# A change to a kernel

A Trainium2 kernel in raw Bass. Each change is traced through the code before it is run; then its result is given, and at the end why.

## The inputs

From the reference program:

~~~python
kernel_name = 'mk_macaron_d1_jaxref_r8_d026f2'
~~~

The reference program's inputs, by name, type and shape:

~~~text
L0_attn_x: float32 [16, 256, 128]
L0_attn_Wq: float32 [128, 128]
L0_attn_Wk: float32 [128, 128]
L0_attn_Wv: float32 [128, 128]
L0_attn_Wo: float32 [128, 128]
L0_ffn_ln1_scale: float32 [128]
L0_ffn_ln1_shift: float32 [128]
L0_ffn_wq: float32 [128, 128]
L0_ffn_wk: float32 [128, 128]
L0_ffn_wv: float32 [128, 128]
L0_ffn_wo: float32 [128, 128]
L0_ffn_bo: float32 [128]
L0_ffn_ln2_scale: float32 [128]
L0_ffn_ln2_shift: float32 [128]
L0_ffn_gate_w: float32 [128, 8]
L0_ffn_w1: float32 [8, 128, 256]
L0_ffn_w2: float32 [8, 128, 256]
L0_ffn_w3: float32 [8, 256, 128]
~~~

## The kernel

This version passes the check below. Parts that the changes do not touch are left out, as marked.

~~~python
from contextlib import ExitStack
import concourse.bass as bass
from concourse import mybir
F32 = mybir.dt.float32
F16 = mybir.dt.float16
BF16 = mybir.dt.bfloat16
U32 = mybir.dt.uint32
ALU = mybir.AluOpType
ACT = mybir.ActivationFunctionType
AX = mybir.AxisListType
P = 128
B = 16
T = 2
NT = B * T
H = 16
HD = P // H
G = 4
S = G
GH = H // G
LOADS = 16 * 5
VC = 2 * HD + 1
E = 8
HID = 256
# ... lines 24 to 29 stand in the diff
        self.eng, self.sem, self.base, self.n = eng, sem, base, 0
    def link(self, ins):
        ins.then_inc(self.sem, 1)
        self.n += 1
        self.eng.wait_ge(self.sem, self.base + self.n)
    def end(self, n):
        assert self.n == n, (self.n, n)
def tile_at(array, b):
    return array[:, b, :, :]
def build(nc, x, Wq, Wk, Wv, Wo, ln1_s, ln1_b, wq, wk, wv, wo, bo, ln2_s, ln2_b, gate_w, w1, w2, w3, out):
    ctx = ExitStack()
    def sb(name, shape, dt=F32):
        return ctx.enter_context(nc.sbuf_tensor(name, shape, dt))
    with ctx:
        x_all = sb("x_all", [P, B, T, P])
        yb = sb("yb", [P, T, P])
        y2 = sb("y2", [P, T, P])
        h2t_all = sb("h2t_all", [P, NT, P])
        gates = sb("gates", [P, NT, E])
        route = sb("route", [P, NT, E])
        top = sb("top", [P, NT, 8])
        topi = sb("topi", [P, NT, 8], U32)
        topf = sb("topf", [P, NT, 2])
        prob = sb("prob", [P, NT, 3])
        onehot = sb("onehot", [P, NT, E])
# ... lines 55 to 63 left out
        ident16 = sb("ident16", [P, P], F16)
        identb = sb("identb", [P, P], BF16)
        maskb = sb("maskb", [P, GH, P], BF16)
        sel = sb("sel", [P, 2, 2, G, 4, 4, HD], F16)
        iota_e = sb("iota_e", [P, E])
        half = sb("half", [P, NT])
        st = sb("st", [P, NT, 6])
        mv = sb("mv", [P, NT, 2])
        rs = sb("rs", [P, 6, NT])
        st2 = sb("st2", [P, T, 6])
        mv2 = sb("mv2", [P, T, 2])
# ... lines 75 to 83 stand in the diff
        kst = sb("kst", [P, G, T * P], F16)
        qst = sb("qst", [P, G, GH, T * P], F16)
        v_hl = sb("v_hl", [P, T, H, VC], F16)
        negm = sb("negm", [P, 2, T, GH], F16)
        pf = sb("pf", [P, 2, 3, GH, P])
        p_hi = sb("p_hi", [P, 2, 3, GH, P], F16)
        p_lo = sb("p_lo", [P, 2, 3, GH, P], F16)
        pv_sb = sb("pv_sb", [P, T, H, VC])
        rden = sb("rden", [P, T, H])
        num = sb("num", [P, T, H, HD])
        cx = sb("cx", [P, T, P])
# ... lines 95 to 100 stand in the diff
        banks_n = ctx.enter_context(nc.psum_tensor("banks_n", [P, 3, 512], F32))
        banks_t = ctx.enter_context(nc.psum_tensor("banks_t", [P, 3, 512], F32))
        bank_pv = ctx.enter_context(nc.psum_tensor("bank_pv", [P, 512], F32))
        mx = ctx.enter_context(nc.psum_tensor("bank_mx", [P, 512], F32))
# ... lines 105 to 116 stand in the diff
                       **sems(n, of_soft if soft else of_linear)) for n, soft in enumerate((True, False, True))]
# ... lines 118 to 125 stand in the diff
        order = ["b1", "b3", "b6", "b8"]
        def fill_no(ph, b, name):
            per = 4 if ph["soft"] else 2
            return b * per + order.index(name)
        @block.tensor
        def _(pe):
            def fill(ph, b, name):
                if not (isinstance(b, int) and b == 0 and name == "b1"):
                    pe.wait_ge(ph["emptied"], fill_no(ph, b, name))
            def front_turn(ph, b):
                pe.wait_ge(ph["xn_in"], b + 1)
                for t in range(T):
                    ins = nc.tensor.transpose(psum[0][:, t * P:(t + 1) * P], xn[:, t, :], ident[:, :])
                ins.then_inc(ph["turn_done"], 1)
            def front_v(ph, b):
                pe.wait_ge(ph["ht_in"], b + 1)
                if not (isinstance(b, int) and b == 0):
                    pe.wait_ge(ph["v_out"], b)
                for t in range(T):
                    ins = nc.tensor.matmul(psum[1][:, t * P:(t + 1) * P], ht[:, t * P:(t + 1) * P], w_v[ph["w"]][:, :],
                                           start=(t == 0), stop=True, skip_group_check=True)
# ... lines 147 to 187 stand in the diff
                for t in range(T):
                    ins = nc.tensor.transpose(mx[:, t * P:(t + 1) * P], cx[:, t, :], ident[:, :])
                ins.then_inc(ph["filled"], 1)
            def back_wo(ph, b):
                fill(ph, b, "b3")
                for t in range(T):
                    ins = nc.tensor.matmul(mx[:, t * P:(t + 1) * P], cxt[:, t * P:(t + 1) * P], w_o[ph["w"]][:, :],
                                           start=(t == 0), stop=True, skip_group_check=True)
# ... lines 196 to 202 left out
            def back_gate(ph, b):
                fill(ph, b, "b8")
                for t in range(T):
                    ins = nc.tensor.matmul(mx[:, t * E:(t + 1) * E], h2t[:, t * P:(t + 1) * P], gw[:, :],
                                           start=(t == 0), stop=True, skip_group_check=True)
                ins.then_inc(ph["filled"], 1)
# ... lines 209 to 215 stand in the diff
                for j in range(GH):
                    for c, (tq, tk) in enumerate(((0, 0), (1, 1), (1, 0))):
                        ins = nc.tensor.matmul(banks_n[:, c, j * P:(j + 1) * P], qst[:, g, j, tq * P:(tq + 1) * P],
                                               kst[:, g, tk * P:(tk + 1) * P],
                                               start=(c == 2 and j == 0), stop=True, skip_group_check=True)
                ins.then_inc(ph["scored"], 1)
            def turned(ph, b, g):
# ... lines 223 to 229 stand in the diff
                if not (isinstance(b, int) and b == 0 and g < free):
                    pe.wait_ge(ph["exped"], b * S + g + 1 - free)
                for c, (tk, tq) in enumerate(((0, 0), (1, 1), (0, 1))):
                    ins = nc.tensor.matmul(banks[:, c, :], kst[:, g, tk * P:(tk + 1) * P],
                                           qst[:, g, :, tq * P:(tq + 1) * P],
                                           start=True, stop=not ph["soft"], skip_group_check=True)
                    for j in range(GH if ph["soft"] else 0):
                        ins = nc.tensor.matmul(banks_t[:, c, j * P:(j + 1) * P],
                                               negm[:, g % 2, tq, j:j + 1].to_broadcast([P, P]), ident16[:, :],
# ... lines 239 to 245 stand in the diff
                for j in range(GH):
                    h = GH * g + j
                    for tq, blocks in enumerate((((0, 0),), ((0, 2), (1, 1)))):
                        o = (tq * (H // 2) + h % (H // 2)) * VC
                        todo = [(src, tk, c) for tk, c in blocks for src in (p_hi, p_lo)]
                        for i, (src, tk, c) in enumerate(todo):
                            ins = nc.tensor.matmul(bank_pv[:, o:o + VC], src[:, g % 2, c, j, :],
                                                   v_hl[:, tk, h, :], start=(i == 0), stop=(i == len(todo) - 1),
                                                   skip_group_check=True)
                ins.then_inc(ph["pv_done"], 1)
            def next_natural(ph, b, g, last):
                if ph["soft"] and g + 1 < S:
                    natural(ph, b, g + 1)
                elif ph["soft"] and not last:
                    natural(ph, b + 1, 0)
            def iteration(ph, b, place=2, last=False):
                for g in range(S):
                    next_natural(ph, b, g, last)
# ... lines 264 to 267 left out
                    turned(ph, b, g)
# ... lines 269 to 295 left out
            def experts(m):
                K = E * HC
                def down(c, k):
                    e, hc = divmod(k, HC)
                    pe.wait_ge(m["hid_in"], c * K + k + 1)
                    if hc == 0 and not (isinstance(c, int) and c == 0 and e < 2):
                        pe.wait_ge(m["added"], c * E + e - 1)
                    for t in range(CH):
                        ins = nc.tensor.matmul(psum[4 + e % 2][:, t * P:(t + 1) * P],
                                               hid[:, k % 2, t * P:(t + 1) * P], w3s[:, e, hc, :],
                                               start=(hc == 0 and t == 0), stop=(hc == HC - 1), skip_group_check=True)
                    ins.then_inc(m["down_done"], 1)
                def chunk(c, first=False):
                    for k in range(K):
                        e, hc = divmod(k, HC)
                        if not (first and k < 2):
                            pe.wait_ge(m["hid_in"], c * K + k - 1)
                        for w in range(2):
                            ins = nc.tensor.matmul(psum[2 * (k % 2) + w][:, :], w12[:, e, w, hc * P:(hc + 1) * P],
# ... lines 315 to 319 left out
                        elif not first:
                            down(c - 1, K - 1)
                chunk(0, first=True)
                with pe.Fori(1, NT // CH) as c:
                    chunk(c)
                down(NT // CH - 1, K - 1)
            pe.wait_ge(w_in, weights_in)
            pe.wait_ge(consts, 1)
            for n, ph in enumerate(phases):
# ... lines 329 to 364 stand in the diff
                if ph["soft"]:
                    if not (isinstance(b, int) and b == 0 and g < 2):
                        sc.wait_ge(ph["p_lo_in"], b * S + g - 1)
                    nc.scalar.activation(pf[:, g % 2, :, :, :].rearrange(flat),
                                         banks_t[:, :, :].rearrange("p a b -> p (a b)"), ACT.Exp,
                                         scale=HD ** -0.5).then_inc(ph["exped"], 1)
                else:
                    if not (isinstance(b, int) and b == 0 and g < 2):
                        sc.wait_ge(ph["pv_done"], b * S + g - 1)
                    nc.scalar.copy(p_hi[:, g % 2, :, :, :].rearrange(flat),
                                   (banks_t if g % 2 else banks_n)[:, :, :].rearrange("p a b -> p (a b)")).then_inc(ph["p_hi_in"], 1)
            def p_high(ph, b, g):
                if not ph["soft"]:
                    return
                sc.wait_ge(ph["masked"], b * S + g + 1)
                if not (isinstance(b, int) and b == 0 and g < 2):
                    sc.wait_ge(ph["pv_done"], b * S + g - 1)
                flat = "p a b c -> p (a b c)"
                nc.scalar.copy(p_hi[:, g % 2, :, :, :].rearrange(flat), pf[:, g % 2, :, :, :].rearrange(flat))\
                    .then_inc(ph["p_hi_in"], 1)
            def pv_read(ph, b, hf):
                sc.wait_ge(ph["pv_done"], b * S + 2 * (hf + 1))
                nc.scalar.copy(pv_sb[:, :, hf * 8:(hf + 1) * 8, :],
                               bank_pv[:, 0:T * 8 * VC].rearrange("p (t h d) -> p t h d", t=T, h=8))\
                    .then_inc(ph["pv_out"], 1)
            def ctx_turned(ph, b):
                sc.wait_ge(ph["filled"], fill_no(ph, b, "b1") + 1)
                nc.scalar.copy(cxt[:, :], mx[:, 0:T * P]).then_inc(ph["emptied"], 1)
            def h2_turned(ph, b):
                sc.wait_ge(ph["filled"], fill_no(ph, b, "b6") + 1)
# ... lines 395 to 398 left out
            def gates_out(ph, b):
                sc.wait_ge(ph["filled"], fill_no(ph, b, "b8") + 1)
# ... lines 401 to 419 left out
            def attention(ph):
# ... lines 421 to 425 left out
                p_high(ph, B - 1, S - 1)
# ... lines 427 to 434 left out
            def experts(m):
                K = E * HC
                sc.wait_ge(m["route_in"], 1)
                nc.scalar.activation(prob[:, :, 0], prob[:, :, 0], ACT.Exp).then_inc(m["e_in"], 1)
                def chunk(c, first=False):
                    for k in range(K):
                        sc.wait_ge(m["up_done"], c * K + k + 1)
                        if not (first and k < 2):
                            sc.wait_ge(m["hid_in"], c * K + k - 1)
                        nc.scalar.activation(act_s[:, k % 2, :], psum[2 * (k % 2)][:, :], ACT.Silu)\
                            .then_inc(m["silu_in"], 1)
                chunk(0, first=True)
                with sc.Fori(1, NT // CH) as c:
                    chunk(c)
            sc.wait_ge(w_in, weights_in)
            for n, ph in enumerate(phases):
                attention(ph)
                if ph["soft"]:
# ... lines 453 to 467 stand in the diff
                for t in range(T):
                    ins = nc.vector.tensor_scalar(xn[:, t, :], x_all[:, b, t, :], of(mv[:, :, 0], t),
                                                  of(rs[:, 5 if ph["soft"] else 1, :], t), ALU.subtract, ALU.mult)
                ins.then_inc(ph["xn_in"], 1)
            def back_y(ph, b):
                def of(array, t):
                    return array[:, bass.ds(T * b + t, 1)]
                for t in range(T):
                    ins = nc.vector.tensor_scalar(yb[:, t, :], x_all[:, b, t, :], of(mv[:, :, 0], t),
                                                  of(rs[:, 1, :], t), ALU.subtract, ALU.mult)
                ins.then_inc(ph["y_in"], 1)
            def front_ht(ph, b):
                ve.wait_ge(ph["turn_done"], b + 1)
                if ph["soft"]:
                    nc.vector.tensor_scalar(ht[:, :], psum[0][:, 0:T * P], ln[:, 0:1], ln[:, 1:2], ALU.mult, ALU.add)\
                        .then_inc(ph["ht_in"], 1)
                else:
                    nc.vector.tensor_copy(ht[:, :], psum[0][:, 0:T * P]).then_inc(ph["ht_in"], 1)
# ... lines 486 to 536 stand in the diff
                ve.wait_ge(ph["scored"], b * S + g + 1)
                nc.vector.tensor_reduce(negm[:, g % 2, 0, :], banks_n[:, 0, :].rearrange("p (h k) -> p h k", h=GH),
                                        AX.X, ALU.max, negate=True)
                nc.vector.tensor_reduce(negm[:, g % 2, 1, :],
                                        banks_n[:, 1:3, :].rearrange("p c (h k) -> p h c k", h=GH),
                                        AX.XY, ALU.max, negate=True).then_inc(ph["negm_in"], 1)
            def p_low(ph, b, g):
                ve.wait_ge(ph["p_hi_in"], b * S + g + 1)
                flat = "p a b c -> p (a b c)"
                lo, hi = p_lo[:, g % 2, :, :, :].rearrange(flat), p_hi[:, g % 2, :, :, :].rearrange(flat)
                if ph["soft"]:
                    nc.vector.tensor_tensor(lo, pf[:, g % 2, :, :, :].rearrange(flat), hi, ALU.subtract)\
                        .then_inc(ph["p_lo_in"], 1)
                else:
                    nc.vector.tensor_tensor(lo, (banks_t if g % 2 else banks_n)[:, :, :].rearrange("p a b -> p (a b)"), hi, ALU.subtract)\
                        .then_inc(ph["exped"], 1)
            def back_context(ph, b):
                c = Chain(ve, ph["cv_back"], b * ph["back_links"])
                ve.wait_ge(ph["pv_out"], 2 * b + 2)
                if ph["soft"]:
                    c.link(nc.vector.tensor_tensor(num[:, :, :, :], pv_sb[:, :, :, 0:HD], pv_sb[:, :, :, HD + 1:VC],
                                                   ALU.add))
                    c.link(nc.vector.reciprocal(rden[:, :, :], pv_sb[:, :, :, HD]))
                else:
                    c.link(nc.vector.tensor_scalar(rden[:, :, :], pv_sb[:, :, :, HD], 1e-6, None, ALU.max))
                    nc.vector.tensor_tensor(num[:, :, :, :], pv_sb[:, :, :, 0:HD], pv_sb[:, :, :, HD + 1:VC], ALU.add)
                    c.link(nc.vector.reciprocal(rden[:, :, :], rden[:, :, :]))
# ... lines 564 to 566 left out
            def back_add(ph, b):
                ve.wait_ge(ph["filled"], fill_no(ph, b, "b3") + 1)
                src = mx[:, 0:T * P].rearrange("p (t d) -> p t d", t=T)
# ... lines 570 to 575 left out
                ve.wait_ge(ph["y_bias"], b + 1)
                nc.vector.tensor_tensor(y2[:, :, :], src, yb[:, :, :], ALU.add).then_inc(ph["emptied"], 1)
                ve.wait_ge(ph["emptied"], fill_no(ph, b, "b3") + 1)
# ... lines 579 to 583 left out
                nc.vector.scalar_tensor_tensor(x_all[:, b, :, :], y2[:, :, :], 0.5, x_all[:, b, :, :],
                                               ALU.mult, ALU.add).then_inc(ph["x_in"], 1)
                c.end(ph["back_links"])
            def back_norm(ph, b):
                ve.wait_ge(ph["rstd2"], b + 1)
# ... lines 589 to 630 left out
            def experts(ph, m):
                c = Chain(ve, m["chain"], 0)
                ve.wait_ge(ph["emptied"], fill_no(ph, B - 1, "b8") + 1)
                ve.wait_ge(ph["x_in"], B)
# ... lines 635 to 643 left out
                ve.wait_ge(m["e_in"], 1)
# ... lines 645 to 653 left out
                c.link(nc.vector.tensor_tensor(route[:, :, :], route[:, :, :], onehot[:, :, :], ALU.add))
                K = E * HC
                def product(cc, k):
                    ve.wait_ge(m["silu_in"], cc * K + k + 1)
                    if not (isinstance(cc, int) and cc == 0 and k < 2):
                        ve.wait_ge(m["down_done"], cc * K + k - 1)
                    nc.vector.tensor_tensor(hid[:, k % 2, :], psum[2 * (k % 2) + 1][:, :], act_s[:, k % 2, :],
                                            ALU.mult).then_inc(m["hid_in"], 1)
                def add(cc, e):
                    ve.wait_ge(m["down_done"], cc * K + HC * (e + 1))
                    if not (isinstance(cc, int) and cc == 0 and e == 0):
                        ve.wait_ge(m["added"], cc * E + e)
                    for t in range(CH):
                        y = x_all[:, :, :, :].rearrange("p b t d -> p (b t) d")[:, bass.ds(cc * CH + t, 1), :]\
                            .rearrange("p a d -> p (a d)")
                        r = route[:, bass.ds(cc * CH + t, 1), e:e + 1].rearrange("p a b -> p (a b)")
                        ins = nc.vector.scalar_tensor_tensor(y, psum[4 + e % 2][:, t * P:(t + 1) * P], r, y,
                                                             ALU.mult, ALU.add)
                    ins.then_inc(m["added"], 1)
                def chunk(cc, first=False):
                    for k in range(K):
                        product(cc, k)
                        if k >= 2 and k % 2 == 0:
                            add(cc, k // 2 - 1)
                        if k == 0 and not first:
                            add(cc - 1, E - 1)
                chunk(0, first=True)
                with ve.Fori(1, NT // CH) as cc:
# ... lines 682 to 688 stand in the diff
                attention(ph)
                if not ph["soft"]:
                    ve.wait_ge(ph["emptied"], fill_no(ph, B - 1, "b3") + 1)
                if ph["soft"]:
                    experts(ph, mixtures[n // 2])
        @block.gpsimd
        def _(gp):
            pools = sem("pools")
            c = Chain(gp, pools, 0)
            def diag(t, fill=1.0):
                c.link(nc.gpsimd.memset(t, 0.0))
                c.link(nc.gpsimd.affine_select(out=t, in_=t, pattern=[[-1, P]], compare_op=ALU.not_equal, fill=fill,
# ... lines 701 to 704 left out
            c.link(nc.gpsimd.memset(maskb[:, :, :], 0.0))
            c.link(nc.gpsimd.affine_select(out=maskb[:, :, :], in_=maskb[:, :, :], pattern=[[0, GH], [-1, P]],
                                           compare_op=ALU.is_ge, fill=BIG, base=0, channel_multiplier=1))
            c.link(nc.gpsimd.memset(sel[:, :, :, :, :, :, :], 0.0))
            for k, rows in enumerate((((0, 1), (2,)), ((0, 2), (1,)))):
                for part, blocks in enumerate(rows):
                    for r in blocks:
                        at = sel[:, k, part, :, :, r, :]
# ... lines 713 to 736 stand in the diff
                                        ALU.add).then_inc(ph["y_bias"], 1)
            def back_rstd(ph, b):
                c = Chain(gp, ph["cp_back"], b)
                gp.wait_ge(ph["stats2"], b + 1)
                apart(gp)
                c.link(nc.gpsimd.tensor_scalar(rs2[:, 0, :], mv2[:, :, 1], EPS, None, ALU.add))
                nc.gpsimd.tensor_tensor(rs2[:, 1, :], rs2[:, 0, :], half[:, 0:T], ALU.pow).then_inc(ph["rstd2"], 1)
            def causal(ph, b, g):
                def select(src):
                    at = src[:, g % 2, 0:2, :, :].rearrange("p a b c -> p (a b c)")
                    return nc.gpsimd.affine_select(out=at, in_=at, pattern=[[0, 2 * GH], [1, P]],
                                                   compare_op=ALU.is_ge, fill=0.0, base=0, channel_multiplier=-1)
                gp.wait_ge(ph["exped"], b * S + g + 1)
                apart(gp)
                if ph["soft"]:
                    select(pf).then_inc(ph["masked"], 1)
                else:
                    select(p_hi)
                    select(p_lo).then_inc(ph["p_lo_in"], 1)
            def iteration(ph, b, place=2):
                for g in range(S):
                    causal(ph, b, g)
                    if ph["soft"] and g == 0 and place > 1:
                        back_rstd(ph, b - 2)
# ... lines 761 to 767 stand in the diff
                    iteration(ph, b)
                if ph["soft"]:
                    back_rstd(ph, B - 2)
                    back_bias(ph, B - 1)
                    back_rstd(ph, B - 1)
            gp.wait_ge(w_in, weights_in)
            for ph in phases:
# ... lines 775 to 781 stand in the diff
                    sy.dma_start(dst, src).then_inc(w_in, 16)
                    n += 1
            for k, src in enumerate((ln1_s, ln1_b, ln2_s, ln2_b)):
                sy.dma_start(ln[:, k:k + 1], src.rearrange("(p a) -> p a", a=1)).then_inc(w_in, 16)
                n += 1
            sy.dma_start(bo_b[:, :], bo.unsqueeze(0).to_broadcast([P, P])).then_inc(w_in, 16)
            sy.dma_start(gw[:, :], gate_w).then_inc(w_in, 16)
            n += 2
# ... lines 790 to 838 stand in the diff
            sy.wait_ge(mixtures[1]["added"], NT // CH * E)
            sy.dma_start(out.rearrange("b (t p) d -> p b t d", p=P), x_all[:, :, :, :]).then_inc(outs, 16)
            sy.wait_ge(outs, 16)
_INS = ["L0_attn_x", "L0_attn_Wq", "L0_attn_Wk", "L0_attn_Wv", "L0_attn_Wo", "L0_ffn_ln1_scale", "L0_ffn_ln1_shift",
        "L0_ffn_wq", "L0_ffn_wk", "L0_ffn_wv", "L0_ffn_wo", "L0_ffn_bo", "L0_ffn_ln2_scale", "L0_ffn_ln2_shift",
# ... lines 844 to 859 left out
~~~

## The check

Each version is built for the chip and then run in the instruction-level simulator with its race detector on. The run must end, and the outputs must be finite and agree with the reference within bounds. A version can fail by a data race, a semaphore race, a deadlock, NaN or inf, wrong values, a read of memory that it has not written, or a refusal by the build. The simulator fills memory that was never written with NaN and refuses most reads of bytes that still belong to an earlier tile. The race detector takes semaphore waits and drains, with what follows from them, as order. Queue order serves between TensorE's matmuls and transposes, except in the row-tile case below; on another engine it does not order a compute instruction's write after an earlier compute instruction's read, whatever the distance. It also counts as data races, when nothing orders them, two engines on one PSUM bank and 32-partition quadrant, reads included; two matmuls from different row tiles of one tiling mode into one bank and quadrant; and two Pool instructions in which different Q7 cores both read or both write the same 16 partitions, the cores being counted from each operand's start partition. A wait on an engine's compute instruction covers its earlier compute instructions. Most reads of SBUF or PSUM bytes last written under another tensor's name are refused, padding included.

## Change 1, to the kernel above

~~~diff
--- before.py
+++ after.py
@@ -24,6 +24,7 @@
 HC = HID // P
 CH = 4
 EPS = 1e-5
+STATS = (range(0, 6), range(6, NT))
 BIG = -1e30
 class Chain:
     def __init__(self, eng, sem, base):
@@ -75,9 +76,6 @@
         rs2 = sb("rs2", [P, 2, T])
         xn = sb("xn", [P, T, P])
         ht = sb("ht", [P, T * P])
-        qk_f = sb("qk_f", [P, 2, T * P])
-        qk_hi = sb("qk_hi", [P, 2, T * P], F16)
-        qk_lo = sb("qk_lo", [P, 2, T * P], F16)
         q_all = sb("q_all", [P, B, G, T * P], F16)
         k_all = sb("k_all", [P, B, G, T * P], F16)
         v_all = sb("v_all", [P, B, T, H, VC], F16)
@@ -95,6 +93,10 @@
         cxt = sb("cxt", [P, T * P])
         n2 = sb("n2", [P, T, P])
         h2t = sb("h2t", [P, T * P])
+        qk_hi, qk_lo = [a[:, :, :, :, :].rearrange("p a b c d -> p (a b c d)")[:, 0:2 * 2 * T * P]
+                        .rearrange("p (n k m) -> p n k m", n=2, k=2) for a in (p_hi, p_lo)]
+        qk_f = pf[:, :, :, :, :].rearrange("p a b c d -> p (a b c d)")[:, 0:2 * T * P]\
+            .rearrange("p (k m) -> p k m", k=2)
         spare = pf[:, :, :, :, :].rearrange("p a b c d -> p (a b c d)")
         act_s = spare[:, 0:2 * CH * P].rearrange("p (a b) -> p a b", a=2)
         hid = spare[:, 2 * CH * P:4 * CH * P].rearrange("p (a b) -> p a b", a=2)
@@ -105,12 +107,13 @@
         psum = [banks_n[:, n, :] for n in range(3)] + [banks_t[:, n, :] for n in range(3)]
         def sem(name):
             return ctx.enter_context(nc.semaphore(name))
-        x_in, w_in, consts, outs, passed = sem("x_in"), sem("w_in"), sem("consts"), sem("outs"), sem("passed")
-        weights_in = 16 * 22
+        x_in, w_in, consts, outs, passed = [sem("tokens_in_0"), sem("tokens_in_1")], sem("w_in"), sem("consts"), sem("outs"), sem("passed")
+        w_moe = sem("w_moe")
+        weights_in, moe_in = 16 * 14, 16 * 8
         def sems(n, names):
             return {name: sem(f"{name}_{n}") for name in names.split()}
         both = ("filled emptied stats rstd xn_in hi_in v_hi turned exped p_hi_in p_lo_in pv_done pv_out cx_in cv_back "
-                "cp_front ht_in v_done qk_done v_out qk_out spread_done q_out k_out turn_done ")
+                "cp_front ht_in v_done qk_done v_out qk_out spread_done act_spread dve_spread turn_done ")
         of_soft = both + "y_in y_bias scored negm_in masked stats2 rstd2 n2_in cp_back x_in h2_in"
         of_linear = both + "neg_in exp_in full_in"
         phases = [dict(soft=soft, w=0 if soft else 1, back_links=4 if soft else 2,
@@ -118,8 +121,8 @@
         mixtures = [dict(**sems(f"m{n}", "up_done silu_in hid_in down_done added route_in chain e_in"))
                     for n in range(2)]
         for n, ph in enumerate(phases):
-            ph["qk_loaded"] = [sem(f"qk_loaded_{n}_{g}") for g in range(G)]
-            ph["v_loaded"] = [sem(f"v_loaded_{n}_{g}") for g in range(G)]
+            ph["qk_loaded"] = [sem(f"qk_loaded_{n}_{hf}") for hf in range(2)]
+            ph["v_loaded"] = [sem(f"v_loaded_{n}_{hf}") for hf in range(2)]
         block = ctx.enter_context(nc.Block())
         def apart(eng):
             eng.sem_inc(passed, 1)
@@ -147,41 +150,46 @@
                 ins.then_inc(ph["v_done"], 1)
             def front_qk(ph, b):
                 if not (isinstance(b, int) and b == 0):
-                    pe.wait_ge(ph["qk_out"], b)
+                    pe.wait_ge(ph["qk_out" if ph["soft"] else "full_in"], b)
                 for k in range(2):
                     ins = nc.tensor.matmul(psum[2][:, k * 256:(k + 1) * 256], w_qk[ph["w"]][:, k, :], ht[:, :],
                                            start=(k == 0), stop=True, skip_group_check=True)
                 ins.then_inc(ph["qk_done"], 1)
-            def front_spread(ph, b):
+            def front_spread(ph, b, buf):
                 pe.wait_ge(ph["qk_out"], b + 1)
-                for k, out_sem in enumerate(("q_out", "k_out")):
-                    if not (isinstance(b, int) and b == 0):
-                        pe.wait_ge(ph[out_sem], b * 2)
+                for k in range(2):
                     for g in range(G):
-                        bank = (psum[3:] + [bank_pv])[2 * k + g // 2]
+                        n = 2 * k + g // 2
+                        if g % 2 == 0 and n in (0, 3) and not (isinstance(b, int) and b == 0):
+                            if n == 0:
+                                pe.wait_ge(ph["act_spread"], b * 3)
+                            else:
+                                pe.wait_ge(ph["dve_spread"], b)
+                        bank = (psum[3:] + [bank_pv])[n]
                         for part, src in enumerate((qk_hi, qk_lo)):
                             ins = nc.tensor.matmul(bank[:, g % 2 * 256:(g % 2 + 1) * 256],
                                                    sel[:, k, part, g, :, :, :].rearrange("p a b c -> p (a b c)"),
-                                                   src[:, k, :], start=(g % 2 == 0 and part == 0), stop=(part == 1),
-                                                   skip_group_check=True)
+                                                   src[:, buf, k, :], start=(g % 2 == 0 and part == 0),
+                                                   stop=(part == 1), skip_group_check=True)
                         if g % 2:
                             ins.then_inc(ph["spread_done"], 1)
+            def front_step(ph, b, buf, first=False, last=False):
+                front_v(ph, b)
+                front_qk(ph, b)
+                if not last:
+                    front_turn(ph, b + 1)
+                if not first:
+                    front_spread(ph, b - 1, 1 - buf)
             def front(ph):
                 front_turn(ph, 0)
-                front_v(ph, 0)
-                front_qk(ph, 0)
-                front_turn(ph, 1)
-                with pe.Fori(1, B - 1) as b:
-                    front_v(ph, b)
-                    front_spread(ph, b - 1)
-                    front_qk(ph, b)
-                    front_turn(ph, b + 1)
-                front_v(ph, B - 1)
-                front_spread(ph, B - 2)
-                front_qk(ph, B - 1)
-                front_spread(ph, B - 1)
-                pe.wait_ge(ph["q_out"], 2 * B)
-                pe.wait_ge(ph["k_out"], 2 * B)
+                front_step(ph, 0, 0, first=True)
+                with pe.Fori(1, B - 1, 2) as b:
+                    front_step(ph, b, 1)
+                    front_step(ph, b + 1, 0)
+                front_step(ph, B - 1, 1, last=True)
+                front_spread(ph, B - 1, 1)
+                pe.wait_ge(ph["act_spread"], 3 * B)
+                pe.wait_ge(ph["dve_spread"], B)
             def back_turn(ph, b):
                 pe.wait_ge(ph["cx_in"], b + 1)
                 fill(ph, b, "b1")
@@ -209,7 +217,7 @@
             def natural(ph, b, g):
                 if not (isinstance(b, int) and b == 0 and g == 0):
                     pe.wait_ge(ph["negm_in"], b * S + g)
-                pe.wait_ge(ph["qk_loaded"][g], LOADS * (b + 1))
+                pe.wait_ge(ph["qk_loaded"][g // 2], LOADS * (b + 1))
                 for c in range(2):
                     nc.tensor.matmul(banks_n[:, c, :], identb[:, :], maskb[:, :, :].rearrange("p a b -> p (a b)"),
                                      start=True, stop=False, skip_group_check=True)
@@ -223,7 +231,7 @@
                 if ph["soft"]:
                     pe.wait_ge(ph["negm_in"], b * S + g + 1)
                 else:
-                    pe.wait_ge(ph["qk_loaded"][g], LOADS * (b + 1))
+                    pe.wait_ge(ph["qk_loaded"][g // 2], LOADS * (b + 1))
                 banks, free = (banks_t, 1) if ph["soft"] or g % 2 else (banks_n, 2)
                 if not ph["soft"]:
                     free = 2
@@ -239,7 +247,7 @@
                                                start=False, stop=True, skip_group_check=True)
                 ins.then_inc(ph["turned"], 1)
             def values(ph, b, g):
-                pe.wait_ge(ph["v_loaded"][g], 16 * (b + 1))
+                pe.wait_ge(ph["v_loaded"][g // 2], 16 * (b + 1))
                 pe.wait_ge(ph["p_lo_in"], b * S + g + 1)
                 if g % 2 == 0 and not (isinstance(b, int) and b == 0 and g == 0):
                     pe.wait_ge(ph["pv_out"], 2 * b + g // 2)
@@ -329,36 +337,43 @@
                 attention(ph)
                 if ph["soft"]:
                     pe.wait_ge(ph["h2_in"], B)
+                    pe.wait_ge(w_moe, moe_in)
                     experts(mixtures[n // 2])
         @block.scalar
         def _(sc):
-            def spread_q(ph, b):
-                for n in range(2):
+            def spread_out(ph, b):
+                for n, (dst, half_of) in enumerate(((q_all, 0), (q_all, 1), (k_all, 0))):
                     sc.wait_ge(ph["spread_done"], 4 * b + n + 1)
-                    nc.scalar.copy(q_all[:, b, 2 * n:2 * n + 2, :].rearrange("p a b -> p (a b)"), psum[3 + n][:, :])\
-                        .then_inc(ph["q_out"], 1)
-            def qk_high(ph, b):
-                if ph["soft"]:
-                    sc.wait_ge(ph["qk_done"], b + 1)
-                    nc.scalar.copy(qk_hi[:, :, :].rearrange("p a b -> p (a b)"), psum[2][:, :])\
-                        .then_inc(ph["hi_in"], 1)
+                    nc.scalar.copy(dst[:, b, 2 * half_of:2 * half_of + 2, :].rearrange("p a b -> p (a b)"),
+                                   psum[3 + n][:, :]).then_inc(ph["act_spread"], 1)
+            def qk_high(ph, b, buf):
+                sc.wait_ge(ph["qk_done"], b + 1)
+                hi = qk_hi[:, buf, :, :].rearrange("p a b -> p (a b)")
+                if ph["soft"]:
+                    nc.scalar.copy(hi, psum[2][:, :]).then_inc(ph["hi_in"], 1)
                 else:
-                    sc.wait_ge(ph["neg_in"], b + 1)
-                    nc.scalar.activation(qk_f[:, :, :], qk_f[:, :, :], ACT.Exp).then_inc(ph["exp_in"], 1)
+                    if not (isinstance(b, int) and b == 0):
+                        sc.wait_ge(ph["qk_out"], b)
+                    nc.scalar.activation(qk_f[:, :, :].rearrange("p a b -> p (a b)"), psum[2][:, :], ACT.Exp)\
+                        .then_inc(ph["exp_in"], 1)
                     sc.wait_ge(ph["full_in"], b + 1)
-                    nc.scalar.copy(qk_hi[:, :, :], qk_f[:, :, :]).then_inc(ph["hi_in"], 1)
+                    nc.scalar.copy(hi, qk_f[:, :, :].rearrange("p a b -> p (a b)")).then_inc(ph["hi_in"], 1)
             def v_high(ph, b):
                 sc.wait_ge(ph["v_done"], b + 1)
                 nc.scalar.copy(v_all[:, b, :, :, 0:HD], psum[1][:, 0:T * P].rearrange("p (t h d) -> p t h d", t=T, h=H))\
                     .then_inc(ph["v_hi"], 1)
+            def front_step(ph, b, buf, first=False):
+                v_high(ph, b)
+                qk_high(ph, b, buf)
+                if not first:
+                    spread_out(ph, b - 1)
             def front(ph):
-                v_high(ph, 0)
-                qk_high(ph, 0)
-                with sc.Fori(1, B) as b:
-                    v_high(ph, b)
-                    spread_q(ph, b - 1)
-                    qk_high(ph, b)
-                spread_q(ph, B - 1)
+                front_step(ph, 0, 0, first=True)
+                with sc.Fori(1, B - 1, 2) as b:
+                    front_step(ph, b, 1)
+                    front_step(ph, b + 1, 0)
+                front_step(ph, B - 1, 1)
+                spread_out(ph, B - 1)
             def exps(ph, b, g):
                 sc.wait_ge(ph["turned"], b * S + g + 1)
                 flat = "p a b c -> p (a b c)"
@@ -453,15 +468,14 @@
                     experts(mixtures[n // 2])
         @block.vector
         def _(ve):
-            def front_stats(ph):
-                for n in range(NT):
+            def front_stats(ph, part):
+                for n in STATS[part]:
                     ins = nc.vector.bn_stats(st[:, n, :], x_all[:, n // T, n % T, :])
                 ins.then_inc(ph["stats"], 1)
-                ve.wait_ge(ph["stats"], 1)
-                for n in range(NT):
+                ve.wait_ge(ph["stats"], 2 * part + 1)
+                for n in STATS[part]:
                     ins = nc.vector.bn_aggr(mv[:, n, :], st[:, n, :])
                 ins.then_inc(ph["stats"], 1)
-                ve.wait_ge(ph["rstd"], 1)
             def front_norm(ph, b):
                 def of(array, t):
                     return array[:, bass.ds(T * b + t, 1)]
@@ -486,51 +500,57 @@
             def qk_elu(ph, b):
                 if ph["soft"]:
                     return
-                flat = "p a b -> p (a b)"
-                ve.wait_ge(ph["qk_done"], b + 1)
-                nc.vector.tensor_scalar(qk_f[:, :, :].rearrange(flat), psum[2][:, :], 0.0, None, ALU.min)\
-                    .then_inc(ph["neg_in"], 1)
+                flat = qk_f[:, :, :].rearrange("p a b -> p (a b)")
                 ve.wait_ge(ph["exp_in"], b + 1)
-                nc.vector.scalar_tensor_tensor(qk_f[:, :, :].rearrange(flat), psum[2][:, :], 0.0,
-                                               qk_f[:, :, :].rearrange(flat), ALU.max, ALU.add)\
+                nc.vector.tensor_scalar(flat, flat, 1.0, None, ALU.min).then_inc(ph["neg_in"], 1)
+                ve.wait_ge(ph["neg_in"], b + 1)
+                nc.vector.scalar_tensor_tensor(flat, psum[2][:, :], 0.0, flat, ALU.max, ALU.add)\
                     .then_inc(ph["full_in"], 1)
-            def qk_low(ph, b):
-                flat = "p a b -> p (a b)"
+            def qk_low(ph, b, buf):
                 ve.wait_ge(ph["hi_in"], b + 1)
-                nc.vector.tensor_tensor(qk_lo[:, :, :].rearrange(flat),
-                                        psum[2][:, :] if ph["soft"] else qk_f[:, :, :].rearrange(flat),
-                                        qk_hi[:, :, :].rearrange(flat), ALU.subtract).then_inc(ph["qk_out"], 1)
-            def spread_k(ph, b):
-                for n, bank in enumerate((psum[5], bank_pv)):
-                    ve.wait_ge(ph["spread_done"], 4 * b + n + 3)
-                    nc.vector.tensor_copy(k_all[:, b, 2 * n:2 * n + 2, :].rearrange("p a b -> p (a b)"), bank[:, :])\
-                        .then_inc(ph["k_out"], 1)
+                nc.vector.tensor_tensor(qk_lo[:, buf, :, :].rearrange("p a b -> p (a b)"),
+                                        psum[2][:, :] if ph["soft"] else qk_f[:, :, :].rearrange("p a b -> p (a b)"),
+                                        qk_hi[:, buf, :, :].rearrange("p a b -> p (a b)"), ALU.subtract)\
+                    .then_inc(ph["qk_out"], 1)
+            def spread_out(ph, b):
+                ve.wait_ge(ph["spread_done"], 4 * b + 4)
+                nc.vector.tensor_copy(k_all[:, b, 2:4, :].rearrange("p a b -> p (a b)"), bank_pv[:, :])\
+                    .then_inc(ph["dve_spread"], 1)
             def v_low(ph, b):
                 ve.wait_ge(ph["v_hi"], b + 1)
                 nc.vector.tensor_tensor(v_all[:, b, :, :, HD + 1:VC],
                                         psum[1][:, 0:T * P].rearrange("p (t h d) -> p t h d", t=T, h=H),
                                         v_all[:, b, :, :, 0:HD], ALU.subtract).then_inc(ph["v_out"], 1)
+            def front_step(ph, b, buf, first=False, last=False, before_last=False):
+                v_low(ph, b)
+                if not last:
+                    front_ht(ph, b + 1)
+                if not (last or before_last):
+                    front_norm(ph, b + 2)
+                qk_elu(ph, b)
+                qk_low(ph, b, buf)
+                if not first:
+                    spread_out(ph, b - 1)
             def front(ph):
-                front_stats(ph)
+                if ph is phases[0]:
+                    ve.wait_ge(x_in[0], 16)
+                front_stats(ph, 0)
+                ve.wait_ge(ph["rstd"], 1)
                 front_norm(ph, 0)
                 front_ht(ph, 0)
                 front_norm(ph, 1)
-                v_low(ph, 0)
-                qk_elu(ph, 0)
-                qk_low(ph, 0)
-                front_ht(ph, 1)
-                with ve.Fori(1, B - 1) as b:
-                    front_norm(ph, b + 1)
-                    v_low(ph, b)
-                    qk_elu(ph, b)
-                    qk_low(ph, b)
-                    front_ht(ph, b + 1)
-                    spread_k(ph, b - 1)
-                v_low(ph, B - 1)
-                qk_elu(ph, B - 1)
-                qk_low(ph, B - 1)
-                spread_k(ph, B - 2)
-                spread_k(ph, B - 1)
+                front_step(ph, 0, 0, first=True)
+                if ph is phases[0]:
+                    ve.wait_ge(x_in[1], 16)
+                front_stats(ph, 1)
+                ve.wait_ge(ph["rstd"], 2)
+                with ve.Fori(1, B - 3, 2) as b:
+                    front_step(ph, b, 1)
+                    front_step(ph, b + 1, 0)
+                front_step(ph, B - 3, 1)
+                front_step(ph, B - 2, 0, before_last=True)
+                front_step(ph, B - 1, 1, last=True)
+                spread_out(ph, B - 1)
             def maxima(ph, b, g):
                 if not ph["soft"]:
                     return
@@ -682,7 +702,6 @@
                     chunk(cc)
                 add(NT // CH - 1, E - 1)
                 ve.wait_ge(m["added"], NT // CH * E)
-            ve.wait_ge(x_in, 16)
             ve.wait_ge(w_in, weights_in)
             ve.wait_ge(consts, 1)
             for n, ph in enumerate(phases):
@@ -713,24 +732,25 @@
                         c.link(nc.gpsimd.affine_select(out=at, in_=at, pattern=[[-32, G], [-8, 4], [-1, HD]],
                                                        compare_op=ALU.not_equal, fill=1.0, base=0,
                                                        channel_multiplier=1))
-            c.link(nc.gpsimd.memset(v_all[:, :, :, :, :].rearrange("p a b c d -> p (a b c d)"), 1.0))
+            c.link(nc.gpsimd.memset(v_all[:, :, :, :, HD:HD + 1].rearrange("p a b c d -> p (a b c) d"), 1.0))
             c.link(nc.gpsimd.memset(qst[:, :, :, :].rearrange("p a b c -> p (a b c)"), 0.0))
             c.link(nc.gpsimd.memset(half[:, :], -0.5))
             nc.gpsimd.iota(iota_e[:, :], pattern=[[1, E]], base=0, channel_multiplier=0,
                            allow_small_or_imprecise_dtypes=True).then_inc(consts, 1)
-            def front_rstd(ph):
-                c = Chain(gp, ph["cp_front"], 0)
-                gp.wait_ge(ph["stats"], 2)
-                c.link(nc.gpsimd.tensor_scalar(rs[:, 0, :], mv[:, :, 1], EPS, None, ALU.add))
+            def front_rstd(ph, part):
+                s = slice(STATS[part][0], STATS[part][-1] + 1)
+                c = Chain(gp, ph["cp_front"], part * (5 if ph["soft"] else 1))
+                gp.wait_ge(ph["stats"], 2 * part + 2)
+                c.link(nc.gpsimd.tensor_scalar(rs[:, 0, s], mv[:, s, 1], EPS, None, ALU.add))
                 if not ph["soft"]:
-                    nc.gpsimd.tensor_tensor(rs[:, 1, :], rs[:, 0, :], half[:, :], ALU.pow).then_inc(ph["rstd"], 1)
+                    nc.gpsimd.tensor_tensor(rs[:, 1, s], rs[:, 0, s], half[:, s], ALU.pow).then_inc(ph["rstd"], 1)
                     return
-                c.link(nc.gpsimd.tensor_tensor(rs[:, 1, :], rs[:, 0, :], half[:, :], ALU.pow))
-                c.link(nc.gpsimd.tensor_tensor(rs[:, 2, :], mv[:, :, 1], rs[:, 1, :], ALU.mult))
-                c.link(nc.gpsimd.tensor_tensor(rs[:, 2, :], rs[:, 2, :], rs[:, 1, :], ALU.mult))
-                c.link(nc.gpsimd.tensor_scalar(rs[:, 3, :], rs[:, 2, :], EPS, None, ALU.add))
-                c.link(nc.gpsimd.tensor_tensor(rs[:, 4, :], rs[:, 3, :], half[:, :], ALU.pow))
-                nc.gpsimd.tensor_tensor(rs[:, 5, :], rs[:, 4, :], rs[:, 1, :], ALU.mult).then_inc(ph["rstd"], 1)
+                c.link(nc.gpsimd.tensor_tensor(rs[:, 1, s], rs[:, 0, s], half[:, s], ALU.pow))
+                c.link(nc.gpsimd.tensor_tensor(rs[:, 2, s], mv[:, s, 1], rs[:, 1, s], ALU.mult))
+                c.link(nc.gpsimd.tensor_tensor(rs[:, 2, s], rs[:, 2, s], rs[:, 1, s], ALU.mult))
+                c.link(nc.gpsimd.tensor_scalar(rs[:, 3, s], rs[:, 2, s], EPS, None, ALU.add))
+                c.link(nc.gpsimd.tensor_tensor(rs[:, 4, s], rs[:, 3, s], half[:, s], ALU.pow))
+                nc.gpsimd.tensor_tensor(rs[:, 5, s], rs[:, 4, s], rs[:, 1, s], ALU.mult).then_inc(ph["rstd"], 1)
             def back_bias(ph, b):
                 gp.wait_ge(ph["y_in"], b + 1)
                 nc.gpsimd.tensor_tensor(yb[:, :, :], yb[:, :, :], bo_b[:, :].unsqueeze(1).to_broadcast([P, T, P]),
@@ -761,7 +781,8 @@
                     if ph["soft"] and g == 1 and place > 0:
                         back_bias(ph, b - 1)
             def attention(ph):
-                front_rstd(ph)
+                front_rstd(ph, 0)
+                front_rstd(ph, 1)
                 iteration(ph, 0, place=0)
                 iteration(ph, 1, place=1)
                 with gp.Fori(2, B) as b:
@@ -775,7 +796,8 @@
                 attention(ph)
         @block.sync
         def _(sy):
-            sy.dma_start(x_all[:, :, :, :], x.rearrange("b (t p) d -> p b t d", p=P)).then_inc(x_in, 16)
+            for n, bs in enumerate((slice(0, STATS[0][-1] // T + 1), slice(STATS[0][-1] // T + 1, B))):
+                sy.dma_start(x_all[:, bs, :, :], x.rearrange("b (t p) d -> p b t d", p=P)[:, bs]).then_inc(x_in[n], 16)
             n = 0
             for k, (q_, k_, v_, o_) in enumerate(((wq, wk, wv, wo), (Wq, Wk, Wv, Wo))):
                 for dst, src in ((w_qk[k][:, 0, :], q_), (w_qk[k][:, 1, :], k_), (w_v[k][:, :], v_), (w_o[k][:, :], o_)):
@@ -790,49 +812,44 @@
             for e0 in (0, 4):
                 for k, src in enumerate((w1, w2)):
                     sy.dma_start(w12[:, e0:e0 + 4, k, :], src[e0:e0 + 4].rearrange("e d h -> d e h"))\
-                        .then_inc(w_in, 16)
-                    n += 1
+                        .then_inc(w_moe, 16)
             for c in range(HC):
                 for e0 in (0, 4):
                     sy.dma_start(w3s[:, e0:e0 + 4, c, :],
-                                 w3[e0:e0 + 4, c * P:(c + 1) * P, :].rearrange("e h d -> h e d")).then_inc(w_in, 16)
-                    n += 1
+                                 w3[e0:e0 + 4, c * P:(c + 1) * P, :].rearrange("e h d -> h e d")).then_inc(w_moe, 16)
             assert n * 16 == weights_in, n
-            def load_qk(ph, b, g):
+            def load_qk(ph, b, hf):
+                gs = slice(2 * hf, 2 * hf + 2)
                 for j in range(GH):
                     rows = slice(32 * j, 32 * (j + 1))
-                    sy.dma_start(qst[rows, g, j, :], q_all[rows, b, g, :]).then_inc(ph["qk_loaded"][g], 16)
-                sy.dma_start(kst[:, g, :], k_all[:, b, g, :]).then_inc(ph["qk_loaded"][g], 16)
-            def load_v(ph, b, g):
-                heads = slice(GH * g, GH * (g + 1))
-                sy.dma_start(v_hl[:, :, heads, :], v_all[:, b, :, heads, :]).then_inc(ph["v_loaded"][g], 16)
-            def next_v(ph, b, g):
-                sy.wait_ge(ph["pv_done"], b * S + g + 1)
-                load_v(ph, b + 1, g)
-            def next_qk(ph, b, g):
-                sy.wait_ge(ph["turned"], b * S + g + 1)
-                load_qk(ph, b + 1, g)
+                    sy.dma_start(qst[rows, gs, j, :], q_all[rows, b, gs, :]).then_inc(ph["qk_loaded"][hf], 16)
+                sy.dma_start(kst[:, gs, :], k_all[:, b, gs, :]).then_inc(ph["qk_loaded"][hf], 16)
+            def load_v(ph, b, hf):
+                heads = slice(8 * hf, 8 * (hf + 1))
+                sy.dma_start(v_hl[:, :, heads, :], v_all[:, b, :, heads, :]).then_inc(ph["v_loaded"][hf], 16)
+            def next_v(ph, b, hf):
+                sy.wait_ge(ph["pv_done"], b * S + 2 * hf + 2)
+                load_v(ph, b + 1, hf)
+            def next_qk(ph, b, hf):
+                sy.wait_ge(ph["turned"], b * S + 2 * hf + 2)
+                load_qk(ph, b + 1, hf)
             def attention(ph):
-                sy.wait_ge(ph["q_out"], 2 * B)
-                sy.wait_ge(ph["k_out"], 2 * B)
+                sy.wait_ge(ph["act_spread"], 3 * B)
+                sy.wait_ge(ph["dve_spread"], B)
                 sy.wait_ge(ph["v_out"], B)
-                for g in range(G):
-                    load_qk(ph, 0, g)
-                for g in range(G):
-                    load_v(ph, 0, g)
-                for g in range(S):
-                    next_qk(ph, 0, g)
-                    if g >= 2:
-                        next_v(ph, 0, g - 2)
+                for hf in range(2):
+                    load_qk(ph, 0, hf)
+                for hf in range(2):
+                    load_v(ph, 0, hf)
+                next_qk(ph, 0, 0)
+                next_qk(ph, 0, 1)
+                next_v(ph, 0, 0)
                 with sy.Fori(1, B - 1) as b:
-                    for g in range(S):
-                        next_qk(ph, b, g)
-                        if g < 2:
-                            next_v(ph, b - 1, g + 2)
-                        else:
-                            next_v(ph, b, g - 2)
-                for g in range(2):
-                    next_v(ph, B - 2, g + 2)
+                    next_qk(ph, b, 0)
+                    next_v(ph, b - 1, 1)
+                    next_qk(ph, b, 1)
+                    next_v(ph, b, 0)
+                next_v(ph, B - 2, 1)
             sy.wait_ge(consts, 1)
             for ph in phases:
                 attention(ph)
~~~

### Trace

1. Hunks in order.
- `STATS = (range(0, 6), range(6, NT))`: splits the statistics in two.
- `qk_f`, `qk_hi`, `qk_lo` lose their own tensors and become views of `pf`, `p_hi`, `p_lo`; hi and lo get two buffers.
- Semaphores: top-level `x_in` becomes a pair, `w_moe` is added, `weights_in` is 16 * 14, `act_spread`/`dve_spread` replace `q_out`/`k_out`, and `qk_loaded`/`v_loaded` go per half.
- TensorE front: new step order, `buf`, and new waits for `psum[3..5]` and `bank_pv`; `natural`, `turned`, `values` wait by `g // 2`.
- ScalarE front: three spread copies; linear Exp straight from `psum[2]`.
- VectorE front: statistics in parts, elu as min after exp, one spread copy.
- Pool: `v_all` memset shrinks to column HD; `front_rstd(ph, part)` works on slices, with a chain base.
- Sync: x in two DMAs, expert weights on `w_moe`, loads per half.

2. Do the views fit, and who last used their bytes? `p_hi` has 2*3*4*128 = 3072 elements per partition and `qk_hi` takes 1024; `qk_f` takes 512 of 3072 in `pf`. The tensor names stay those of `pf`, `p_hi`, `p_lo`. At the start of a later phase, ScalarE writes `qk_hi` after `sc.wait_ge(ph["qk_done"], b + 1)`. That increment follows all earlier TensorE reads, and ScalarE has already waited for the last `pv_done` in `pv_read`. `hid` and `act_s` are ordered through `added`, `xn_in` and `qk_done`. The aliasing holds.

3. Buffer parity. TensorE runs step(0,0), then b = 1, 3, ..., 13 with step(b,1) and step(b+1,0), then step(15,1) and spread(15,1). Step 1 spreads 0 from buffer 0, step 2 spreads 1 from buffer 1, step 15 spreads 14 from buffer 0. ScalarE runs the same trips. VectorE loops b = 1..11, then 13, 14, 15 with buffers 1, 0, 1, so all agree. Rewriting buffer 0 at b = 2 follows `qk_done` >= 3, whose matmul is queued after spread(0) in step 1; that increment covers the read.

4. PSUM banks in the front. `psum[0]`: front_turn(b+1) waits `xn_in` >= b+2, and front_norm(b+1) follows front_ht(b) in VectorE's queue. `psum[1]`: `v_out` follows `v_hi`, so both readers are done. `psum[2]`, soft: `qk_out` >= b comes after both readers. Linear: `full_in` >= b comes from the last reader, after ScalarE's Exp signalled `exp_in`. `psum[3..5]`: `act_spread` >= 3b means all three copies of b-1 have finished; `bank_pv` has `dve_spread` >= b. No two engines meet in a bank.

5. Can the front deadlock? At step b TensorE needs front_ht(b) and front_norm(b+1), both in VectorE's step b-1. VectorE's front_ht(b+1) needs front_turn(b+1), issued after front_qk(b), which needs only qk_low(b-1) or its `full_in`. ScalarE's spread_out(b-1) comes after qk_high(b), and TensorE issues spread(b-1) after front_qk(b). The waits point backwards, so there is no cycle.

6. Linear elu. ScalarE writes Exp into `qk_f` after `qk_out` >= b, which follows the earlier copy through `hi_in`. VectorE then forms min(exp(x), 1) + max(x, 0) with `neg_in` between the two operations. The values equal the old form, with one PSUM input. Sound.

7. Statistics coverage: part 0 is tiles 0 to 5, so b = 0, 1, 2. VectorE norms 0, 1 and, in step 0, 2 before part 1; front_norm(3) comes in step 1 after `ve.wait_ge(ph["rstd"], 2)`. The first DMA carries `slice(0, 3)`. `stats` values are 1, 2, 3, 4, and Pool waits for 2 and 4. Coverage is right.

8. Pool chain base: does `part * (5 if ph["soft"] else 1)` match the number of links? Count the soft branch: rs0 add (1), rs1 pow (2), rs2 mult (3), rs2 mult (4), rs3 add (5), rs4 pow (6), each inside `c.link`; the rs5 mult increments `rstd` instead. That is six links, not five. The linear branch has one, and its base 1 is right.

9. Follow part 1 in phase 0, which is soft. After part 0 `cp_front` holds 6. `Chain(gp, ph["cp_front"], 5)` gives the first link the wait `self.base + self.n` = 6. Its instruction will raise the count to 7, but the wait for 6 is already met. So the second instruction, the pow that reads `rs[:, 0, 6:32]`, starts with no wait on the tensor_scalar that writes those bytes. Its own link waits for 7, which is the first instruction's increment, so rs2 = mv * rs1 reads rs1 unordered as well. Every link trails by one; at the end the link on rs4 waits for 11 while rs4's increment is 12, and the rs5 mult reads rs4 unordered.

10. Could queue order on Pool close this? The check takes only semaphore waits and drains as order outside TensorE. The Trainium skill's GPSIMD page says that completion gates only what waits on the semaphore and does not hold back the next Pool instruction. All cores read their own partitions here, so the silicon might come out right, but the detector has no wait between write and read. No drain stands between these instructions either. The race follows.

11. Is it a semaphore race instead? All `cp_front` increments are Pool's, in order, and nothing clears it; the value 6 comes from part 0's last link, already waited for there. The wait is simply too low. The finding stays with the memory.

12. Remaining places. Weights: 8 + 4 + 2 = 14 on `w_in`, 4 + 4 = 8 on `w_moe`, matching 16 * 14 and 16 * 8; TensorE, the only printed reader of `w12` and `w3s`, waits for `moe_in`. Half loads: 4 + 1 = 5 DMAs, so LOADS fits; reloads wait for `turned` >= 4b + 2hf + 2, after every read of that half. In sync's loop, b = 1: `turned` >= 6, `pv_done` >= 4, `turned` >= 8, `pv_done` >= 6, all reachable; b = 14 loads 15, and the tail loads the last v half.

13. `v_all` memset writes only column HD; columns 0:HD and HD+1:VC come from ScalarE and VectorE for every b, and sync waits for `v_out` B and `consts`. No unwritten byte is read.

14. Weighing: one fault stands, certain on every schedule, in phase 0's `front_rstd(ph, 1)`, where the base is 5 after six links. It is met early, before attention. The forecast is a data race on `rs` between consecutive Pool instructions.

Verdict before the run: it fails with a data race (chance of passing: 4 in 100).

### Result

The version failed with a data race.

~~~text
RaceCondition: Single-core race (core 0)
READ(rs) without proper synchronization with prior op WRITE(rs) which is Pool instruction #32, but this READ is only synchronized with Pool instructions through #31.
Prior Instruction I-7600 :  PL TensorScalarPtr wait:S[stats_0]>=4 out=[dt.float32@rs_set+6:[[192, 128], [1, 26]]] in=[dt.float32@mv_set+13:[[64, 128], [2, 26]], 0.00001] op0=AluOpType.add reverse0=False op1=AluOpType.bypass reverse1=False apply_transpose=False is_tensor_scalar_addr=False is_scalar_tensor_tensor=False is_tensor_tensor_scan=False negate_second_output=False  update:S[cp_front_0]++1
Current Instruction I-7602 :  PL TensorTensor wait:S[cp_front_0]>=6 out=[dt.float32@rs_set+38:[[192, 128], [1, 26]]] in=[dt.float32@rs_set+6:[[192, 128], [1, 26]], dt.float32@half_set+6:[[32, 128], [1, 26]]] op=AluOpType.pow  update:S[cp_front_0]++1
~~~

## Trying a fix

Steps 8 and 9 found this: the write of `rs` by Pool #32 (I-7600) is read by the pow I-7602, whose `cp_front_0` wait is >=6, already met after part 0. The repair must supply six as the soft chain base; the linear base already fits.

~~~diff
--- before.py
+++ after.py
@@ -740,5 +740,5 @@
             def front_rstd(ph, part):
                 s = slice(STATS[part][0], STATS[part][-1] + 1)
-                c = Chain(gp, ph["cp_front"], part * (5 if ph["soft"] else 1))
+                c = Chain(gp, ph["cp_front"], part * (6 if ph["soft"] else 1))
                 gp.wait_ge(ph["stats"], 2 * part + 2)
                 c.link(nc.gpsimd.tensor_scalar(rs[:, 0, s], mv[:, s, 1], EPS, None, ALU.add))
~~~

With base 6 the first link of part 1 waits for 7, the count that its own instruction produces, and the sixth waits for 12, so every read of `rs` follows its write. No wait exceeds the twelve increments, so no deadlock is added. The remaining risk is a fault that the early race hid, in the aliased buffers, the half loads or left-out lines; the printed waits there appear consistent, which favours a pass. Chance of passing: 90 in 100.

The patched version passed the check.

The run confirms that base 6 closes the race on `rs` and that no other fault shows in the patched version, which was not run on a chip. The patch cures the fault: in a soft phase each of part 1's six links now waits for its own instruction. It gives up nothing of the change, since the split statistics stay, and the order it adds is only what the chain was written to give. The linear base needed no mending.

## Why change 1 failed

The rule comes from the check: outside TensorE, a Pool read needs a semaphore wait or a drain after the earlier Pool write, and queue order is not enough. Before the change `front_rstd(ph)` ran once per phase with `Chain(gp, ph["cp_front"], 0)`, so the base was right however many links followed.

Harm on a chip is not settled (not run): the Trainium skill's GPSIMD page says that completion does not hold back the next Pool instruction, but its measured stale read is across different cores, while both operands here start at the same partition and each core reads its own share.

The trace in hindsight. The forecast before the run was right. Step 8 decided it by counting six links against a base of 5, and step 9 followed that to the wait printed in the message. The result bears out step 10, that the detector does not accept Pool queue order here, and step 11's choice of a memory race. The pass of the patched version supports the closures of steps 2 to 7, 12 and 13 under the check, though no run tested those hunks one by one.

To carry over. When a routine with a chained semaphore is split into parts that share one count, recount the links each part increments on every branch, leaving out a last instruction that signals another semaphore, and compare that with the next part's base.
